# Attention, layer norms, banded memory mixing and top-two mixture of experts

A Trainium2 kernel in raw Bass, and a series of changes to it. Each change is traced through the code, then its result is given.

The kernel works on 32 tiles of 128 tokens in a software pipeline: at step `s` the engines handle different tiles, offset by `S_AV`, `S_MIX` and the other lags. For each tile the tensor engine attends, mixes with two weight matrices and calls `memory`, which adds a banded product of the current tile and, where `t % TB > 0`, the previous one, held in the three slots of `z_hi` and `z_lo`. For most tiles the previous tile's part comes from its last 32 rows, which the sync engine copies into the two slots of `z_end`, counted on `z_ended`. Routing then scatters each token's row to two expert lists in `slots_d`, and a second phase loads those rows in 20 groups of four, applies the experts and sends the results to `out`. Five instruction streams run side by side, and only counting semaphores order them.

## The inputs

The reference program's inputs, by name, type and shape:

~~~text
x: float32 [4, 256, 32, 32]
L0_conv_wq: float32 [32, 256]
L0_conv_bq: float32 [32]
L0_conv_wk: float32 [32, 256]
L0_conv_bk: float32 [32]
L0_conv_wv: float32 [256, 256]
L0_conv_bv: float32 [256]
L0_conv_gamma: float32 [1]
L1_attn_W1: float32 [256, 256]
L1_attn_W2: float32 [256, 256]
L1_attn_bias: float32 [256]
L1_ffn_expert_sel: float32 [32, 256]
L1_ffn_keys: float32 [32, 256, 64]
L1_ffn_values: float32 [32, 64, 256]
~~~

## The kernel

This version passes the check below. Parts that the changes do not touch are left out, as marked.

~~~python
import concourse.bass as bass
from concourse import mybir
from contextlib import ExitStack
F32 = mybir.dt.float32
F32R = mybir.dt.float32r
BF16 = mybir.dt.bfloat16
I32 = mybir.dt.int32
U32 = mybir.dt.uint32
ALU = mybir.AluOpType
ACT = mybir.ActivationFunctionType
AX = mybir.AxisListType
P = 128
B, C, H, W = 4, 256, 32, 32
HW = H * W
N = B * HW
TB = HW // P
NT = N // P
CH = C // P
QK = C // 8
WT = P // H
KB = W // WT
REACH = 32
NE, HID = 32, 64
CAP = N + P
ROW = C + 4
ID, WEIGHT, MEAN = C, C + 1, C + 2
HALF = P // 2
SLOT_TILES = (2 * N // HALF + NE) // 2
MIN_FULL = (2 * N - NE * (P - 1)) // P
GROUP = 4
NB = 4
XB = 8
EARLY = 3
SUMS = 4
SUM_ROWS = 8
TAIL_ROWS = 6
IN_PLACE = N - TAIL_ROWS * P
BLK = 8
LN_EPS = 1e-5
PB = NE * (HALF // BLK) // P
PR = NE * BLK // P
FILL_WARM = 6
DRAIN_WARM = 3
PLAN_WARM = 8
FIRST_WARM = 9
WARM = 14
PADROW = 2 * N
S_AV, S_TURN, S_MIX, S_NORM2, S_ROUTE, S_POS, S_SEND = 1, 2, 3, 4, 5, 6, 7
LAST = S_SEND
RB = 5
END_COPY = 7
LAST_FULL = 4
Q_STEP, K_STEP = 2, 3
def attention_moe(nc, x_cm, x_tok, wqk4, bqk4, wvT, bv, gamma, w1, w2, bias, selT, keys, values, out):
    slots_d = nc.dram_tensor("slot_rows", [NE * CAP + P, ROW], F32, kind="Internal").ap()
    with ExitStack() as ctx:
        def sb(name, shape, dt=F32):
            return ctx.enter_context(nc.sbuf_tensor(name, shape, dt))
        def ps(name, shape, dt=F32):
            return ctx.enter_context(nc.psum_tensor(name, shape, dt))
        def sem(name):
            return ctx.enter_context(nc.semaphore(name))
# ... lines 63 to 73 left out
        ident = sb("ident", [P, P])
        band = sb("band", [P, 2 * P])
        band_r = sb("band_r", [P, 2 * P], F32R)
        upper = sb("upper", [P, P], BF16)
        ones_b = sb("ones_b", [P, P], BF16)
# ... lines 79 to 89 left out
        xc = xc_or_xin[:, 0:2 * CH * HW].rearrange("p (b a n) -> p b a n", b=2, a=CH)
        q_s = sb("q_s", [P, 2, TB, H])
        k_s = sb("k_s", [P, 2, WT, KB, W])
        k_once = sb("k_once", [P, KB * W])
# ... lines 94 to 101 left out
        squares = sb("squares", [P, C])
        eps_col = sb("eps_col", [P, 1])
        mv1 = sb("mv1", [P, 2, 2])
        rstd1 = sb("rstd1", [P, 2, 3])
        u1 = sb("u1", [P, 2, C])
        uT_hi = sb("uT_hi", [P, 2, CH, P], F32R)
        uT_lo = sb("uT_lo", [P, 2, CH, P], F32R)
        z_hi = sb("z_hi", [P, 3, C], F32R)
        z_lo = sb("z_lo", [P, 3, C], F32R)
        z_end = sb("z_end", [P, 2, C], F32R)
        band_end = sb("band_end", [P, P], F32R)
        t2 = sb("t2", [P, NT, C])
        w12 = t2[:, NT - 2 * CH:].rearrange("p (s a) n -> p s a n", s=2)
        w12_as = t2[:, NT - 2 * CH:].rearrange("p (s a) n -> p a s n", s=2)
        mv2 = sb("mv2", [P, 2, 2])
        rstd2 = sb("rstd2", [P, 2, 3])
        rows = sb("rows", [P, RB, 2, ROW])
        u2T = sb("u2T", [P, 2, CH, P])
        ex = sb("ex", [P, 2, NE])
        ex1 = sb("ex1", [P, 2, NE])
# ... lines 122 to 128 left out
        picked = sb("picked", [P, 2, 2, NE])
        slot = sb("slot", [P, RB, 2], I32)
        full_i = sb("full_i", [P, NE], I32)
        lists = sb("lists", [P, 3, NE])
# ... lines 133 to 166 left out
        xin_far = t2[:, far:].rearrange("p t n -> p (t n)")[:, 0:(XB - NB) * GROUP * ROW].rearrange(
            "p (b k r) -> p b k r", b=XB - NB, k=GROUP)
        dest = sb("dest", [P, 2 * NB, GROUP], I32)
        wgt = sb("wgt", [P, 2 * NB, GROUP])
# ... lines 171 to 181 left out
        X = ps("X", [P, 2048])
        bank = [X[:, i * 512:(i + 1) * 512] for i in range(4)] + [ps(f"bank{i}", [P, 512])[:, :] for i in range(4, 8)]
        E = X.rearrange("p (w c) -> p w c", w=WT)[:, :, 0:KB * W]
# ... lines 185 to 190 left out
        v_p = bank[7][:, C:2 * C]
        first_k_p, first_q_p = [bank[4], bank[5]], bank[6][:, 0:TB * H]
        first_v_p = [bank[i][:, C:2 * C] for i in (7, 4, 5, 6)]
        BEFORE_E, BEFORE_SUM, BEFORE_E1 = 1, 3, 4
# ... lines 195 to 198 left out
        H_half = [bank[2 + b].rearrange("p (k n) -> p k n", k=GROUP) for b in range(2)]
        Y_p = [[bank[i + side].rearrange("p (k n) -> p k n", k=GROUP // 2) for side in range(2)] for i in (6, 4)]
        ld_wqk, ld_bqk, ld_first = sem("ld_wqk"), sem("ld_bqk"), [sem(f"ld_first{c}") for c in range(2)]
        ld_wv, ld_wmix, ld_bcast, ld_keys = sem("ld_wv"), sem("ld_wmix"), sem("ld_bcast"), sem("ld_keys")
        ld_xc = [sem(f"ld_xc{i}") for i in range(2)]
        ld_xt = [sem(f"ld_xt{i}") for i in range(4)]
        pick_step, next_step, spare_done, warm_ready = sem("pick_step"), sem("next_step"), sem("spare_done"), sem("warm_ready")
        const_raw, const_done, gbv_done = sem("const_raw"), sem("const_done"), sem("gbv_done")
        k_spread = sem("k_spread")
        q_mm, k_mm, q_out, k_out, v_mm, v_out = sem("q_mm"), sem("k_mm"), sem("q_out"), sem("k_out"), sem("v_mm"), sem("v_out")
        e_mm, max_done, centred, exp_done = sem("e_mm"), sem("max_done"), sem("centred"), sem("exp_done")
        sum_done, inv_done, prob_done, av_mm = sem("sum_done"), sem("inv_done"), sem("prob_done"), sem("av_mm")
        t1_done, mv1_done, ve1_done = sem("t1_done"), sem("mv1_done"), sem("ve1_done")
        rstd1_done, u1_done, t1b_done = sem("rstd1_done"), sem("u1_done"), sem("t1b_done")
        w_hi_done, w_lo_done, uT_hi_done = sem("w_hi_done"), sem("w_lo_done"), sem("uT_hi_done")
        uT_mm, uT_lo_done, hz_mm, h_mm, t2_done = sem("uT_mm"), sem("uT_lo_done"), sem("hz_mm"), sem("h_mm"), sem("t2_done")
        band_done, z_hi_done, z_lo_done = sem("band_done"), sem("z_hi_done"), sem("z_lo_done")
        z_ended, end_clear = [sem(f"z_ended{i}") for i in range(2)], sem("end_clear")
        mv2_done, ve2_done, rstd2_done = sem("mv2_done"), sem("ve2_done"), sem("rstd2_done")
        u2_done, u2_copied, u2T_mm, u2T_out = sem("u2_done"), sem("u2_copied"), sem("u2T_mm"), sem("u2T_out")
        lg_mm, ex_done, ex1_done, sig_done = sem("lg_mm"), sem("ex_done"), sem("ex1_done"), sem("sig_done")
        top_done, topi_done, hot_done = sem("top_done"), sem("topi_done"), sem("hot_done")
        hotb_done, pos_mm, seen_done, spot_done = sem("hotb_done"), sem("pos_mm"), sem("seen_done"), sem("spot_done")
        picked_done, slot_done, cols_done = sem("picked_done"), sem("slot_done"), sem("cols_done")
        scattered = [sem(f"scattered{i}") for i in range(RB)]
        cnt_mm, plan, padr_done = sem("cnt_mm"), sem("plan"), sem("padr_done")
        sched_done, sched_mm, sched_out = sem("sched_done"), sem("sched_mm"), sem("sched_out")
        ld_rows = [sem(f"ld_rows{i}") for i in range(XB)]
        nmr1_done, nmr2_done, pads_done = sem("nmr1_done"), sem("nmr2_done"), sem("pads_done")
        mean_done, rebuilt = sem("mean_done"), sem("rebuilt")
# ... lines 229 to 234 left out
        def after(eng, s, n):
            if n > 0:
                eng.wait_ge(s, n)
        def loaded(eng, regs, words, largest):
            eng.reg_load(regs, words)
            return [eng.snap(r, min_val=0, max_val=largest) for r in regs]
        GROUPS = SLOT_TILES // GROUP
        NO_PAD_GROUPS = MIN_FULL // GROUP
        WHOLE_GROUPS = (2 * N - NE * HALF) // P // GROUP
        def parts(n):
            return 1 if n < WHOLE_GROUPS else 2
        def rows_loaded(n):
            return 16 * GROUP * sum(parts(m) for m in range(n % XB, n + 1, XB))
        def row_buffer(n):
            return xin[:, n % XB] if n % XB < NB else xin_far[:, n % XB - NB]
        def tail_rows(r):
            return out[r * N + IN_PLACE:(r + 1) * N, :].rearrange("(p k) e -> p (k e)", k=TAIL_ROWS)
        def tail_half(i):
            return slice(i * TAIL_ROWS * C // 2, (i + 1) * TAIL_ROWS * C // 2)
        def sent_before(n):
            return 16 * GROUP * (n // NB)
        def side_of(k):
            return slice((k % 2) * HID, (k % 2 + 1) * HID)
        def entries(what, n):
            at = n * 2 * GROUP
            part = 2 * what + at // P
            return sched_i[part:part + 1, at % P:at % P + 2 * GROUP]
        def proj_work(s):
            b, j = s // TB + 1, s % TB
            return (b, j) if s >= 0 and b < B else None
        def end_copied(t):
            return 0 <= t < NT - LAST_FULL and t % TB < TB - 1
        def ends_copied(t):
            return len([n for n in range(t % 2, t + 1, 2) if end_copied(n)])
        def k_made(b):
            return 2 + b
        def tile(s, lag):
            return s - lag if 0 <= s - lag < NT else None
        def tiles(s, lag):
            if lag not in (S_MIX, S_NORM2, S_ROUTE):
                return [s - lag] if 0 <= s - lag < NT else []
            if s - lag == NT - 2:
                return [NT - 2, NT - 1]
            return [s - lag] if 0 <= s - lag < NT - 2 else []
        def hz_at(t):
            return bank[1 + t % 2] if t >= NT - 2 else hz_p
        def u2T_at(t):
            return bank[3][:, 0:C].rearrange("p (a n) -> p a n", a=CH) if t == NT - 1 else t2_p
        def pos_at():
            return bank[0][:, C:C + NE]
        def h_at(t):
            return hz_at(t)[:, 0:C]
        def z_at(t):
            return hz_at(t)[:, C:2 * C]
        def xc_loads(b):
            return 16 * (b // 2 + b % 2)
        def v_no(b, j):
            return b * KB + j
        def v_at(b, j):
            return bank[4][:, C:2 * C] if (b, j) == (1, 0) else v_p
        block = ctx.enter_context(nc.Block())
        @block.sync
        def _(sp):
# ... lines 298 to 309 left out
            sp.dma_start(w12[:, 1], w2.rearrange(half, p=P)).then_inc(ld_wmix, 16)
            sp.dma_start(sels[:, :, :], selT.rearrange(half, p=P)).then_inc(ld_wmix, 16)
            def spread_k(b):
                sp.wait_ge(k_out, k_made(b))
                after(sp, e_mm, TB * (b - 1))
                for c in range(WT):
                    for g in range(WT):
                        sp.dma_start(k_s[c * QK:(c + 1) * QK, b % 2, g].rearrange("p j v -> p (j v)"),
                                     k_once[g * QK:(g + 1) * QK, :]).then_inc(k_spread, 16)
            def copy_end(t):
                sp.wait_ge(z_lo_done, t + 1)
                after(sp, h_mm, t)
                for part, z in enumerate((z_hi, z_lo)):
                    sp.dma_start(z_end[part * REACH:(part + 1) * REACH, t % 2, :].bitcast(F32),
                                 z[P - REACH:P, t % 3, :].bitcast(F32)).then_inc(z_ended[t % 2], 16)
            for t in range(NT):
                if t == 4:
                    sp.dma_start(keys_s[:, :, :, :], keys.rearrange("(a p) e h -> p a e h", p=P)).then_inc(ld_keys, 16)
                    for side in range(2):
                        sp.dma_start(values_s[side * HID:(side + 1) * HID, :, :], values).then_inc(ld_keys, 16)
                if t >= 4:
                    sp.wait_ge(t1_done, t - 3)
                sp.dma_start(xt[:, t % 4, :], x_tok[t * P:(t + 1) * P, :]).then_inc(ld_xt[t % 4], 16)
                if end_copied(t - END_COPY):
                    copy_end(t - END_COPY)
                if t % TB == TB - 1 and t // TB + 1 < B:
                    spread_k(t // TB + 1)
                b = t // TB + 2
                if t % TB == 4 and 2 <= b < B:
                    sp.wait_ge(v_mm, v_no(b - 2, KB - 1) + 1)
                    sp.wait_ge(q_mm, b - 1)
                    sp.wait_ge(k_mm, k_made(b - 2))
                    sp.dma_start(xc[:, b % 2, :, :],
                                 x_cm[:, b * HW:(b + 1) * HW].rearrange(half, p=P)).then_inc(ld_xc[b % 2], 16)
            for t in range(NT - END_COPY, NT):
                if end_copied(t):
                    copy_end(t)
            sp.wait_ge(const_done, 1)
            sp.dma_start(slots_d[NE * CAP:NE * CAP + P, :], pad_rows[:, 0, :]).then_inc(spare_done, 16)
            sp.wait_ge(spare_done, 16)
            sp.wait_ge(sched_out, 1)
            starts = [sp.alloc_register(f"start{k}") for k in range(2 * GROUP)]
            def load_group(n):
                start = loaded(sp, starts, entries(1, n), NE * CAP)
                if n == 0:
                    for i in range(RB):
                        sp.wait_ge(scattered[i], 2 * 16 * len(range(i, NT, RB)))
                if n == NB:
                    sp.wait_ge(u2_copied, NT)
                if n >= XB:
                    sp.wait_ge(cols_out, 2 * (n - XB) + 2)
                    sp.wait_ge(rebuilt, n - XB + 1)
                for k in range(GROUP):
                    if parts(n) == 1:
                        sp.dma_start(row_buffer(n)[:, k, :], slots_d[bass.ds(start[2 * k], P), :]).then_inc(ld_rows[n % XB], 16)
                    else:
                        for r in range(2):
                            sp.dma_start(row_buffer(n)[r * HALF:(r + 1) * HALF, k, :],
                                         slots_d[bass.ds(start[2 * k + r], HALF), :]).then_inc(ld_rows[n % XB], 16)
            for n in range(GROUPS):
                if n == NO_PAD_GROUPS:
                    sp.wait_ge(pads_done, 16 * (PB + PR))
                load_group(n)
            for i in range(NB):
# ... lines 374 to 380 left out
        def _(pool):
            g = nc.gpsimd
            g.memset(ident[:, :], 0.0).then_inc(const_raw, 1)
            g.memset(upper[:, :], 1.0).then_inc(const_raw, 1)
            g.iota(band[:, :], pattern=[[1, 2 * P]], base=0, channel_multiplier=-1,
                   allow_small_or_imprecise_dtypes=True).then_inc(const_raw, 1)
            g.memset(pad_rows[:, :, :], 0.0).then_inc(const_raw, 1)
# ... lines 388 to 393 left out
            g.iota(iota_e[:, :, :], pattern=[[0, 3], [1, NE]], base=0, channel_multiplier=0, allow_small_or_imprecise_dtypes=True)
            g.iota(ebase[:, :], pattern=[[CAP, NE]], base=0, channel_multiplier=0, allow_small_or_imprecise_dtypes=True)
            g.iota(entry[:, :], pattern=[[P, 2]], base=0, channel_multiplier=1, allow_small_or_imprecise_dtypes=True)
            g.iota(at_row[:, :], pattern=[[HALF * P, 2]], base=0, channel_multiplier=HALF, allow_small_or_imprecise_dtypes=True)
            g.memset(rowt[:, 3 * NE:3 * NE + 1], float(NE * CAP))
            g.memset(next_e[:, :, :], 1.0).then_inc(next_step, 1)
            pool.wait_ge(next_step, 1)
            g.memset(next_e[:, 0:2, NE - 1:NE], 1.0 - NE)
            g.memset(next_e[:, 2:3, NE - 1:NE], 0.0).then_inc(next_step, 1)
            for cols, pick, per in ((PB, pick_b, HALF // BLK), (PR, pick_r, BLK)):
                g.memset(pick[:, :, :], 1.0).then_inc(pick_step, 1)
            for n, (cols, pick, per) in enumerate(((PB, pick_b, HALF // BLK), (PR, pick_r, BLK))):
                pool.wait_ge(pick_step, 2 + 2 * n)
                g.affine_select(out=pick[:, :, :], in_=pick[:, :, :], compare_op=ALU.is_ge, fill=0.0, base=0,
                                pattern=[[P, cols], [-per, NE]], channel_multiplier=1).then_inc(pick_step, 1)
                pool.wait_ge(pick_step, 3 + 2 * n)
                g.affine_select(out=pick[:, :, :], in_=pick[:, :, :], compare_op=ALU.is_ge, fill=0.0, base=per - 1,
                                pattern=[[-P, cols], [per, NE]], channel_multiplier=-1).then_inc(pick_step, 1)
            g.iota(ebase_b[:, 0, :], pattern=[[CAP // BLK - HALF // BLK, NE]], base=0, channel_multiplier=0,
                   allow_small_or_imprecise_dtypes=True)
            g.iota(ebase_b[:, 1, :], pattern=[[CAP // BLK, NE]], base=0, channel_multiplier=0,
# ... lines 415 to 432 left out
            def layer_norm_factors(t, mv_t, rstd, used, ve_done, rstd_done, nmr_done):
                pool.wait_ge(ve_done, t + 1)
                after(pool, used, t - 1)
                g.tensor_tensor(rstd[:, t % 2, 1:2], rstd[:, t % 2, 0:1], half_neg[:, :], ALU.pow).then_inc(rstd_done, 1)
                pool.wait_ge(rstd_done, t + 1)
                g.tensor_scalar(rstd[:, t % 2, 2:3], mv_t[:, 0:1], rstd[:, t % 2, 1:2], -1.0 / C,
                                ALU.mult, ALU.mult).then_inc(nmr_done, 1)
            def scatter_rows(t, r):
                g.indirect_dma_start(
                    out=slots_d, out_offset=bass.IndirectOffsetOnAxis(ap=slot[:, t % RB, r:r + 1], axis=0),
                    in_=rows[:, t % RB, r, :], in_offset=None).then_inc(scattered[t % RB], 16)
            def add_bias(t):
                if t == 0:
                    pool.wait_ge(ld_bcast, 48)
                pool.wait_ge(t1_done, t + 1)
                after(pool, t2_done, t - 2)
                g.tensor_tensor(t1b[:, t % 3], t1[:, t % 3], biasb[:, :], ALU.add).then_inc(t1b_done, 1)
            def rows_complete(t):
                pool.wait_ge(slot_done, t + 1)
                pool.wait_ge(cols_done, t + 1)
            def send(t):
                rows_complete(t)
                scatter_rows(t, 0)
                scatter_rows(t, 1)
            def scale_by_sums(t):
                pool.wait_ge(inv_done, t + 1)
                g.tensor_tensor(prob[:, t % 2], prob[:, t % 2],
                                ginv[:, t % 2].unsqueeze(2).to_broadcast([P, WT * KB, W]), ALU.mult).then_inc(prob_done, 1)
            def first_factors(t):
                layer_norm_factors(t, mv1[:, t % 2], rstd1, u1_done, ve1_done, rstd1_done, nmr1_done)
            def second_factors(t):
                layer_norm_factors(t, mv2[:, t % 2], rstd2, u2_copied, ve2_done, rstd2_done, nmr2_done)
# ... lines 465 to 478 left out
            def first_row(t):
                rows_complete(t)
                scatter_rows(t, 0)
            def second_row(t):
                scatter_rows(t, 1)
# ... lines 484 to 503 left out
            def fill_block(c):
                g.indirect_dma_start(
                    out=blocks_d, out_offset=bass.IndirectOffsetOnAxis(ap=pad_b_i[:, c:c + 1], axis=0),
                    in_=pad_rows[:, :, :].rearrange("p k c -> p (k c)"), in_offset=None,
                    bounds_check=NE * CAP // BLK - 1, oob_is_err=False).then_inc(pads_done, 16)
            def fill_row(c):
                g.indirect_dma_start(
                    out=slots_d, out_offset=bass.IndirectOffsetOnAxis(ap=pad_r_i[:, c:c + 1], axis=0),
                    in_=pad_rows[:, 0, :], in_offset=None,
                    bounds_check=NE * CAP - 1, oob_is_err=False).then_inc(pads_done, 16)
            for c in range(PR):
                fill_row(c)
            def send_group(n):
                pool.wait_ge(cols_out, 2 * n + 2)
                for k in range(GROUP):
                    pool.wait_ge(y_out, GROUP * n + k + 1)
                    g.indirect_dma_start(
                        out=out, out_offset=bass.IndirectOffsetOnAxis(ap=dest[:, n % (2 * NB), k:k + 1], axis=0),
                        in_=yb[:, n % NB, k, :], in_offset=None,
                        bounds_check=2 * N - 1, oob_is_err=False).then_inc(y_sent[n % NB], 16)
            pool.wait_ge(ld_rows[1], rows_loaded(1))
            for c in range(PB):
                fill_block(c)
# ... lines 527 to 535 left out
        def _(act):
            a = nc.scalar
            def q_evac(b, src):
                act.wait_ge(q_mm, b + 1)
                after(act, e_mm, TB * (b - 1))
                a.activation(q_s[:, b % 2].rearrange("p t h -> p (t h)"), src, ACT.Identity, bias=bqk[:, 1:2]).then_inc(q_out, 1)
            def k_evac(b):
                act.wait_ge(k_mm, k_made(b))
                after(act, k_spread, 16 * WT * WT * (b - 1))
                a.activation(k_once.rearrange("p (j v) -> p j v", j=KB), qk_p.rearrange("p (v j) -> p j v", j=KB), ACT.Identity, bias=bqk[:, 0:1]).then_inc(k_out, 1)
# ... lines 546 to 549 left out
            def first_norm(t):
                act.wait_ge(nmr1_done, t + 1)
                after(act, uT_mm, t - 1)
                a.activation(u1[:, t % 2], t1[:, t % 3], ACT.Identity, bias=rstd1[:, t % 2, 2:3],
                             scale=rstd1[:, t % 2, 1:2]).then_inc(u1_done, 1)
            def squared(x, mv_t, rstd_t, t, x_done, rstd_done, mv_done, ve_done):
                act.wait_ge(x_done, t + 1)
                after(act, ve_done, t)
                a.activation(squares[:, :], x, ACT.Square, bias=mv_t[:, 0:1], scale=-float(C),
                             accum_out=mv_t[:, 1:2]).then_inc(mv_done, 1)
                act.wait_ge(mv_done, t + 1)
                after(act, rstd_done, t - 1)
                a.activation(rstd_t[:, 0:1], mv_t[:, 1:2], ACT.Identity, bias=eps_col[:, 0:1], scale=1.0 / C ** 3).then_inc(ve_done, 1)
            def first_squares(t):
                squared(t1[:, t % 3], mv1[:, t % 2], rstd1[:, t % 2], t, t1_done, rstd1_done, mv1_done, ve1_done)
            def second_squares(t):
                squared(t2[:, t], mv2[:, t % 2], rstd2[:, t % 2], t, t2_done, rstd2_done, mv2_done, ve2_done)
            def turned(t):
                act.wait_ge(uT_mm, t + 1)
                after(act, hz_mm, t - 1)
                a.activation(uT_hi[:, t % 2], uT_p, ACT.Copy).then_inc(uT_hi_done, 1)
            def z_high(t):
                act.wait_ge(hz_mm, t + 1)
                after(act, h_mm, t - 1)
                if end_copied(t - 3):
                    act.wait_ge(z_ended[(t - 3) % 2], 32 * ends_copied(t - 3))
                a.activation(z_hi[:, t % 3], z_at(t), ACT.Copy).then_inc(z_hi_done, 1)
            def second_turned(t):
                act.wait_ge(u2T_mm, t + 1)
                after(act, lg_mm, t - 1)
                a.activation(u2T[:, t % 2], u2T_at(t), ACT.Copy).then_inc(u2T_out, 1)
            def logits_exp(t):
                act.wait_ge(lg_mm, t + 1)
                after(act, ex1_done, t - 1)
                a.activation(ex[:, t % 2], lg_p, ACT.Exp, scale=-1.0).then_inc(ex_done, 1)
            def second_copy(t):
                a.activation(rows[:, t % RB, 1, 0:C], t2[:, t], ACT.Identity, bias=rstd2[:, t % 2, 2:3],
                             scale=rstd2[:, t % 2, 1:2]).then_inc(u2_copied, 1)
            def second_norm(t):
                act.wait_ge(nmr2_done, t + 1)
                after(act, scattered[t % RB], 32 * (t // RB))
                a.activation(rows[:, t % RB, 0, 0:C], t2[:, t], ACT.Identity, bias=rstd2[:, t % 2, 2:3],
                             scale=rstd2[:, t % 2, 1:2]).then_inc(u2_done, 1)
            def second_factors_kept(t):
                a.activation(rows[:, t % RB, 0, MEAN + 1:MEAN + 2], rstd2[:, t % 2, 0:1], ACT.Copy,
                             scale=rstd2[:, t % 2, 1:2])
                a.activation(rows[:, t % RB, 0, MEAN:MEAN + 1], mv2[:, t % 2, 0:1], ACT.Copy, scale=1.0 / C).then_inc(mean_done, 1)
            def columns_written(t):
                a.activation(rows[:, t % RB, :, ID], out_ids[:, t, :], ACT.Copy)
                act.wait_ge(top_done, t + 1)
                a.activation(rows[:, t % RB, :, WEIGHT], top[:, t % 4, 0:2], ACT.Copy).then_inc(cols_done, 1)
            for s in range(NT):
                for t in tiles(s, S_MIX):
# ... lines 603 to 612 left out
                    columns_written(t)
                for t in tiles(s, S_NORM2):
                    second_squares(t)
                for t in tiles(s, S_ROUTE):
                    logits_exp(t)
                if s == 0:
                    act.wait_ge(ld_wmix, 48)
                    a.activation(w12_hi[:, :, :, :], w12_as, ACT.Copy).then_inc(w_hi_done, 1)
                    act.wait_ge(const_done, 1)
                    for side in range(2):
                        a.activation(band_end[side * REACH:(side + 1) * REACH, :], band[P - REACH:P, P:2 * P], ACT.Copy)
                    a.activation(band_r[:, :], band[:, :], ACT.Copy).then_inc(band_done, 1)
                work = proj_work(s)
                if work and work[1] == Q_STEP:
                    q_evac(work[0], qk_p)
                elif work and work[1] == K_STEP:
                    k_evac(work[0])
                for t in tiles(s, S_NORM2):
                    second_norm(t)
                for t in tiles(s, S_MIX):
# ... lines 633 to 679 left out
            def transposed(n):
                for q in range(2):
                    act.wait_ge(T_mm, 2 * n + q + 1)
                    if n >= 2:
                        act.wait_ge(H_mm, n - 1)
                    a.activation(uT[:, n % 2, 2 * q:2 * q + 2], T_p[q], ACT.Copy).then_inc(T_out, 1)
            def residual(n):
                after(act, y_sent[n % NB], sent_before(n))
                act.wait_ge(ld_rows[n % XB], rows_loaded(n))
                for k in range(GROUP):
                    done = a.activation(yb[:, n % NB, k, :], row_buffer(n)[:, k, 0:C], ACT.Identity,
                                        bias=row_buffer(n)[:, k, MEAN:MEAN + 1], scale=row_buffer(n)[:, k, MEAN + 1:MEAN + 2])
                done.then_inc(rebuilt, 1)
            experts = [act.alloc_register(f"keys_expert{k}") for k in range(2 * GROUP)]
            def keys_copied(n):
                expert = loaded(act, experts, entries(0, n), NE - 1)
                if n >= 2:
                    act.wait_ge(H_mm, n - 1)
                for k in range(GROUP):
                    for r in range(parts(n)):
                        into = kk_two[:, n % 2, k // 2] if parts(n) == 1 else kk_half[:, n % 2, k]
                        done = a.activation(into[:, :, side_of(k if parts(n) == 1 else r)], keys_s[:, :, bass.ds(expert[2 * k + r], 1), :].rearrange(
                            "p a e n -> p a (e n)"), ACT.Copy)
                done.then_inc(keys_out, 1)
            act.wait_ge(sched_out, 1)
            act.wait_ge(ld_keys, 48)
            keys_copied(0)
            transposed(0)
            for n in range(EARLY):
                residual(n)
                keys_copied(n + 1)
                transposed(n + 1)
            transposed(EARLY + 1)
            for n in range(EARLY, GROUPS):
                if n + 1 < GROUPS:
# ... lines 715 to 725 left out
        def _(dve):
            v = nc.vector
            def first_k_evac(c):
                dve.wait_ge(k_mm, c + 1)
                v.tensor_scalar(k_s[:, 0, :, :, c * W // 2:(c + 1) * W // 2],
                                first_k_p[c].rearrange("p (v j g) -> p g j v", g=WT, j=KB),
                                bqk[:, 0:1], None, ALU.add).then_inc(k_out, 1)
            def v_evac(b, j):
                dve.wait_ge(v_mm, v_no(b, j) + 1)
                after(dve, av_mm, TB * (b - 1))
                src = first_v_p[j % len(first_v_p)] if b == 0 else v_at(b, j)
                v.scalar_tensor_tensor(out=vT[:, b % 2, j, :], in0=src, scalar=gam[:, 0:1], in1=gbv[:, :],
                                       op0=ALU.mult, op1=ALU.add).then_inc(v_out, 1)
            v.memset(warm[:, :], 0.0).then_inc(warm_ready, 1)
            v.memset(z_end[2 * REACH:P, :, :].bitcast(F32), 0.0)
            v.memset(band_end[2 * REACH:P, :].bitcast(F32), 0.0).then_inc(end_clear, 1)
            dve.wait_ge(ld_bqk, 16)
            for c in range(2):
                first_k_evac(c)
            def z_low(t):
                dve.wait_ge(z_hi_done, t + 1)
                v.tensor_tensor(z_lo[:, t % 3], z_at(t), z_hi[:, t % 3].bitcast(F32), ALU.subtract).then_inc(z_lo_done, 1)
            def first_sum(t):
                dve.wait_ge(av_mm, t + 1)
                dve.wait_ge(ld_xt[t % 4], 16 * (t // 4 + 1))
                after(dve, t1b_done, t - 2)
                after(dve, u1_done, t - 2)
                after(dve, nmr1_done, t - 1)
                v.scalar_tensor_tensor(out=t1[:, t % 3], in0=av_p, scalar=1.0, in1=xt[:, t % 4], op0=ALU.mult, op1=ALU.add,
                                       accum_out=mv1[:, t % 2, 0:1]).then_inc(t1_done, 1)
            def turned_low(t):
                dve.wait_ge(uT_hi_done, t + 1)
                v.tensor_tensor(uT_lo[:, t % 2], uT_p, uT_hi[:, t % 2].bitcast(F32), ALU.subtract).then_inc(uT_lo_done, 1)
            def second_sum(t):
                dve.wait_ge(h_mm, t + 1)
                dve.wait_ge(t1b_done, t + 1)
                after(dve, mean_done, t - 1)
                v.scalar_tensor_tensor(out=t2[:, t], in0=h_at(t), scalar=1.0, in1=t1b[:, t % 3], op0=ALU.mult, op1=ALU.add,
                                       accum_out=mv2[:, t % 2, 0:1]).then_inc(t2_done, 1)
            def chosen(t):
                dve.wait_ge(topi_done, t + 1)
                v.tensor_tensor(hot[:, t % 2], iota_e[:, 0:2, :], topi[:, t % 2, 0:2].unsqueeze(2).to_broadcast([P, 2, NE]),
                                ALU.is_equal).then_inc(hot_done, 1)
            def both_chosen(t):
                dve.wait_ge(hot_done, t + 1)
                after(dve, pos_mm, t - 1)
                v.tensor_tensor(hotb[:, t % 2], hot[:, t % 2, 0], hot[:, t % 2, 1], ALU.add).then_inc(hotb_done, 1)
            def place(t):
                dve.wait_ge(pos_mm, t + 1)
                v.tensor_tensor(spot[:, t % 2], pos_at(), ebase[:, :], ALU.add).then_inc(spot_done, 1)
                if t < NT - 1:
                    v.tensor_tensor(seen[:, :], seen[:, :], hotb[:, t % 2], ALU.add).then_inc(seen_done, 1)
            def entry_rows(t):
                dve.wait_ge(spot_done, t + 1)
                v.tensor_tensor(picked[:, t % 2], hot[:, t % 2],
                                spot[:, t % 2].unsqueeze(1).to_broadcast([P, 2, NE]), ALU.mult).then_inc(picked_done, 1)
            def rows_of_slots(t):
                dve.wait_ge(picked_done, t + 1)
                after(dve, scattered[t % RB], 32 * (t // RB))
                with nc.allow_low_precision(reason="a sum of whole numbers below 2**24, written as int32"):
                    v.tensor_reduce(slot[:, t % RB], picked[:, t % 2], AX.X, ALU.add).then_inc(slot_done, 1)
            for s in range(NT):
                work = proj_work(s - 1)
# ... lines 789 to 844 left out
            def place_rows(t):
                place(t)
                entry_rows(t)
                rows_of_slots(t)
            def plus_one(t):
                dve.wait_ge(ex_done, t + 1)
                v.tensor_scalar(ex1[:, t % 2], ex[:, t % 2], 1.0, None, ALU.add).then_inc(ex1_done, 1)
            def sigmoid(t):
                dve.wait_ge(ex1_done, t + 1)
                v.reciprocal(sig[:, t % 2], ex1[:, t % 2]).then_inc(sig_done, 1)
            def two_best(t):
                dve.wait_ge(sig_done, t + 1)
                after(dve, cols_done, t - 3)
                v.max(top[:, t % 4], sig[:, t % 2]).then_inc(top_done, 1)
            def best_places(t):
                dve.wait_ge(top_done, t + 1)
                v.max_index(topi[:, t % 2], top[:, t % 4], sig[:, t % 2]).then_inc(topi_done, 1)
            def last_bias(t):
                dve.wait_ge(t1b_done, NT - S_MIX)
                dve.wait_ge(t1_done, t + 1)
                after(dve, t2_done, t - 2)
                v.tensor_tensor(t1b[:, t % 3], t1[:, t % 3], biasb[:, :], ALU.add).then_inc(t1b_done, 1)
# ... lines 867 to 994 left out
            def hidden(n):
# ... lines 996 to 998 left out
                for r in range(2):
                    side = side_of(r)
                    if parts(n) == 1:
                        v.tensor_scalar(hT[side, n % 2], H_two[n % 2][side, :, r, :], 0.0, None, ALU.max).then_inc(hid_out, 1)
                    else:
                        tokens = slice(r * HALF, (r + 1) * HALF)
                        v.tensor_scalar(hT_half[side, n % 2, :, tokens], H_half[n % 2][side, :, tokens], 0.0, None,
                                        ALU.max).then_inc(hid_out, 1)
            def columns(n):
                dve.wait_ge(ld_rows[n % XB], rows_loaded(n))
                after(dve, y_sent[n % NB], sent_before(n - NB))
                v.tensor_copy(dest[:, n % (2 * NB), :], row_buffer(n)[:, :, ID]).then_inc(cols_out, 1)
                v.tensor_copy(wgt[:, n % (2 * NB), :], row_buffer(n)[:, :, WEIGHT]).then_inc(cols_out, 1)
            def weighted(n):
                dve.wait_ge(cols_out, 2 * n + 2)
# ... lines 1014 to 1031 left out
            for i in range(RB):
                dve.wait_ge(scattered[i], 2 * 16 * len(range(i, NT, RB)))
            values_copied(0)
            for n in range(EARLY):
# ... lines 1036 to 1053 left out
        def _(pe):
            m = nc.tensor
            def first_k_proj(c):
                for a in range(CH):
                    mm = m.matmul(first_k_p[c], wqk[:, a, 0:4 * QK], xc[:, 0, a, c * 512:(c + 1) * 512],
                                  start=(a == 0), stop=(a == CH - 1))
                mm.then_inc(k_mm, 1)
            def k_proj(b):
                for a in range(CH):
                    tokens = xc[:, b % 2, a, :].rearrange("p (v j g) -> p g v j", g=WT, j=KB)
                    for g in range(WT):
                        mm = m.matmul(qk_p[g * QK:(g + 1) * QK, :], wqk[:, a, 0:QK], tokens[:, g],
                                      start=(a == 0), stop=(a == CH - 1))
                mm.then_inc(k_mm, 1)
            def q_proj(b, dst):
                for a in range(CH):
                    tokens = xc[:, b % 2, a, :].rearrange("p (t w h) -> p w t h", w=WT, h=H)
                    for c in range(WT):
                        mm = m.matmul(dst[c * QK:(c + 1) * QK, :], wqk[:, a, 4 * QK:5 * QK], tokens[:, c],
                                      start=(a == 0), stop=(a == CH - 1))
                mm.then_inc(q_mm, 1)
            def v_proj(b, j, dst):
                if b > 0 and j == 0:
                    pe.wait_ge(ld_xc[b % 2], xc_loads(b))
                terms = [(xc[:, b % 2, a, j * P:(j + 1) * P], wv[:, a, :]) for a in range(CH)]
                for i, (x, w) in enumerate(terms):
                    mm = m.matmul(dst, x, w, start=(i == 0), stop=(i == len(terms) - 1))
                mm.then_inc(v_mm, 1)
# ... lines 1082 to 1135 left out
            def mix(t):
                pe.wait_ge(uT_lo_done, t + 1)
                if t < NT - 2:
                    after(pe, t2_done, t)
                else:
                    pe.wait_ge(centred, NT)
                pe.wait_ge(w_lo_done, 1)
                terms = [(u, w, a) for a in range(CH) for u, w in ((uT_hi, w12_hi), (uT_hi, w12_lo), (uT_lo, w12_hi))]
                for i, (u, w, a) in enumerate(terms):
                    mm = m.matmul(hz_at(t), u[:, t % 2, a, :], w[:, a].rearrange("p s n -> p (s n)"),
                                  start=(i == 0), stop=(i == len(terms) - 1))
                mm.then_inc(hz_mm, 1)
            def second_turn(t):
                pe.wait_ge(u2_done, t + 1)
                if t < NT - 1:
                    after(pe, u2T_out, t)
                    after(pe, ex_done, t)
                else:
                    pe.wait_ge(centred, NT)
                for a in range(CH):
                    mm = m.transpose(u2T_at(t)[:, a, :], rows[:, t % RB, 0, a * P:(a + 1) * P], ident[:, :])
                mm.then_inc(u2T_mm, 1)
            def memory(t):
                pe.wait_ge(z_lo_done, t + 1)
                pe.wait_ge(band_done, 1)
                terms = [(band_r[:, 0:P], z[:, t % 3, :]) for z in (z_hi, z_lo)]
                if end_copied(t - 1):
                    pe.wait_ge(end_clear, 1)
                    pe.wait_ge(z_ended[(t - 1) % 2], 32 * ends_copied(t - 1))
                    terms.append((band_end[:, :], z_end[:, (t - 1) % 2, :]))
                elif t % TB > 0:
                    terms += [(band_r[:, P:2 * P], z[:, (t - 1) % 3, :]) for z in (z_hi, z_lo)]
                for i, (b_, z) in enumerate(terms):
                    mm = m.matmul(h_at(t), b_, z, start=False, stop=(i == len(terms) - 1), skip_group_check=True)
                mm.then_inc(h_mm, 1)
            def logits(t):
                pe.wait_ge(u2T_out, t + 1)
                after(pe, ex_done, t)
                for a in range(CH):
                    mm = m.matmul(lg_p, u2T[:, t % 2, a, :], sels[:, a, :], start=(a == 0), stop=(a == CH - 1))
                mm.then_inc(lg_mm, 1)
            def attend(t):
                b = t // TB
                pe.wait_ge(prob_done, t + 1)
                pe.wait_ge(v_out, min(t + 1 + TB, B * KB) if t > 0 else KB)
                after(pe, t1_done, t)
                pr = prob[:, t % 2].rearrange("p (j w) v -> p j (w v)", w=WT)
                for j in range(KB):
                    mm = m.matmul(av_p, pr[:, j, :], vT[:, b % 2, j, :], start=(j == 0), stop=(j == KB - 1))
                mm.then_inc(av_mm, 1)
            def turn(t):
                pe.wait_ge(u1_done, t + 1)
                after(pe, uT_lo_done, t)
                for a in range(CH):
                    mm = m.transpose(uT_p[:, a, :], u1[:, t % 2, a * P:(a + 1) * P], ident[:, :])
                mm.then_inc(uT_mm, 1)
            for s in range(NT):
# ... lines 1193 to 1208 left out
                work = proj_work(s)
                if work and work[1] in (Q_STEP, K_STEP):
                    b, j = work
                    after(pe, uT_lo_done, s - S_TURN)
# ... lines 1213 to 1232 left out
            def kept_warm(n):
                pe.wait_ge(t1_done, NT)
                for _ in range(n):
                    m.matmul(bank[7], ones_b[:, :], warm[:, :], start=True, stop=True)
# ... lines 1237 to 1272 left out
            def transposes(n):
                pe.wait_ge(ld_rows[n % XB], rows_loaded(n))
                for q in range(2):
                    if n >= 1:
# ... lines 1277 to 1323 left out
def kernel(**inputs):
# ... lines 1325 to 1329 left out
    laid = {
# ... lines 1331 to 1333 left out
        "bqk4": np.stack([np.tile(a["L0_conv_bk"], 4), np.tile(a["L0_conv_bq"], 4)], axis=1),
# ... lines 1335 to 1346 left out
    args = [nc.dram_tensor(k, v.shape, mybir.dt.from_np(v.dtype), kind="ExternalInput").ap() for k, v in laid.items()]
    args.append(nc.dram_tensor("out", [2 * N, C], F32, kind="ExternalOutput").ap())
# ... lines 1349 to 1353 left out
~~~

## The check

Each version is built for the chip and then run in the instruction-level simulator with its race detector on. The run must end, and the outputs must be finite and agree with the reference within bounds. A version can fail by a data race (a PSUM bank conflict among them), a semaphore race, a deadlock, NaN or inf, wrong values, a read of memory that it has not written, or a refusal by the build. The simulator fills memory that was never written with NaN and refuses most reads of bytes that still belong to an earlier tile.

## Change 1, to the kernel above

~~~diff
--- before.py
+++ after.py
@@ -48,8 +48,6 @@
 S_AV, S_TURN, S_MIX, S_NORM2, S_ROUTE, S_POS, S_SEND = 1, 2, 3, 4, 5, 6, 7
 LAST = S_SEND
 RB = 5
-END_COPY = 7
-LAST_FULL = 4
 Q_STEP, K_STEP = 2, 3
 def attention_moe(nc, x_cm, x_tok, wqk4, bqk4, wvT, bv, gamma, w1, w2, bias, selT, keys, values, out):
     slots_d = nc.dram_tensor("slot_rows", [NE * CAP + P, ROW], F32, kind="Internal").ap()
@@ -262,10 +260,6 @@
         def proj_work(s):
             b, j = s // TB + 1, s % TB
             return (b, j) if s >= 0 and b < B else None
-        def end_copied(t):
-            return 0 <= t < NT - LAST_FULL and t % TB < TB - 1
-        def ends_copied(t):
-            return len([n for n in range(t % 2, t + 1, 2) if end_copied(n)])
         def k_made(b):
             return 2 + b
         def tile(s, lag):
@@ -316,12 +310,6 @@
                     for g in range(WT):
                         sp.dma_start(k_s[c * QK:(c + 1) * QK, b % 2, g].rearrange("p j v -> p (j v)"),
                                      k_once[g * QK:(g + 1) * QK, :]).then_inc(k_spread, 16)
-            def copy_end(t):
-                sp.wait_ge(z_lo_done, t + 1)
-                after(sp, h_mm, t)
-                for part, z in enumerate((z_hi, z_lo)):
-                    sp.dma_start(z_end[part * REACH:(part + 1) * REACH, t % 2, :].bitcast(F32),
-                                 z[P - REACH:P, t % 3, :].bitcast(F32)).then_inc(z_ended[t % 2], 16)
             for t in range(NT):
                 if t == 4:
                     sp.dma_start(keys_s[:, :, :, :], keys.rearrange("(a p) e h -> p a e h", p=P)).then_inc(ld_keys, 16)
@@ -330,8 +318,6 @@
                 if t >= 4:
                     sp.wait_ge(t1_done, t - 3)
                 sp.dma_start(xt[:, t % 4, :], x_tok[t * P:(t + 1) * P, :]).then_inc(ld_xt[t % 4], 16)
-                if end_copied(t - END_COPY):
-                    copy_end(t - END_COPY)
                 if t % TB == TB - 1 and t // TB + 1 < B:
                     spread_k(t // TB + 1)
                 b = t // TB + 2
@@ -341,9 +327,6 @@
                     sp.wait_ge(k_mm, k_made(b - 2))
                     sp.dma_start(xc[:, b % 2, :, :],
                                  x_cm[:, b * HW:(b + 1) * HW].rearrange(half, p=P)).then_inc(ld_xc[b % 2], 16)
-            for t in range(NT - END_COPY, NT):
-                if end_copied(t):
-                    copy_end(t)
             sp.wait_ge(const_done, 1)
             sp.dma_start(slots_d[NE * CAP:NE * CAP + P, :], pad_rows[:, 0, :]).then_inc(spare_done, 16)
             sp.wait_ge(spare_done, 16)
@@ -571,8 +554,6 @@
             def z_high(t):
                 act.wait_ge(hz_mm, t + 1)
                 after(act, h_mm, t - 1)
-                if end_copied(t - 3):
-                    act.wait_ge(z_ended[(t - 3) % 2], 32 * ends_copied(t - 3))
                 a.activation(z_hi[:, t % 3], z_at(t), ACT.Copy).then_inc(z_hi_done, 1)
             def second_turned(t):
                 act.wait_ge(u2T_mm, t + 1)
@@ -619,8 +600,6 @@
                     act.wait_ge(ld_wmix, 48)
                     a.activation(w12_hi[:, :, :, :], w12_as, ACT.Copy).then_inc(w_hi_done, 1)
                     act.wait_ge(const_done, 1)
-                    for side in range(2):
-                        a.activation(band_end[side * REACH:(side + 1) * REACH, :], band[P - REACH:P, P:2 * P], ACT.Copy)
                     a.activation(band_r[:, :], band[:, :], ACT.Copy).then_inc(band_done, 1)
                 work = proj_work(s)
                 if work and work[1] == Q_STEP:
@@ -737,8 +716,6 @@
                 v.scalar_tensor_tensor(out=vT[:, b % 2, j, :], in0=src, scalar=gam[:, 0:1], in1=gbv[:, :],
                                        op0=ALU.mult, op1=ALU.add).then_inc(v_out, 1)
             v.memset(warm[:, :], 0.0).then_inc(warm_ready, 1)
-            v.memset(z_end[2 * REACH:P, :, :].bitcast(F32), 0.0)
-            v.memset(band_end[2 * REACH:P, :].bitcast(F32), 0.0).then_inc(end_clear, 1)
             dve.wait_ge(ld_bqk, 16)
             for c in range(2):
                 first_k_evac(c)
@@ -1158,13 +1135,8 @@
             def memory(t):
                 pe.wait_ge(z_lo_done, t + 1)
                 pe.wait_ge(band_done, 1)
-                terms = [(band_r[:, 0:P], z[:, t % 3, :]) for z in (z_hi, z_lo)]
-                if end_copied(t - 1):
-                    pe.wait_ge(end_clear, 1)
-                    pe.wait_ge(z_ended[(t - 1) % 2], 32 * ends_copied(t - 1))
-                    terms.append((band_end[:, :], z_end[:, (t - 1) % 2, :]))
-                elif t % TB > 0:
-                    terms += [(band_r[:, P:2 * P], z[:, (t - 1) % 3, :]) for z in (z_hi, z_lo)]
+                sides = [(band_r[:, 0:P], t)] + ([(band_r[:, P:2 * P], t - 1)] if t % TB > 0 else [])
+                terms = [(b_, z[:, n % 3, :]) for b_, n in sides for z in (z_hi, z_lo)]
                 for i, (b_, z) in enumerate(terms):
                     mm = m.matmul(h_at(t), b_, z, start=False, stop=(i == len(terms) - 1), skip_group_check=True)
                 mm.then_inc(h_mm, 1)
~~~

The change removes the copying of tile ends into `z_end` and the building of `band_end`, so `memory` always takes the previous tile's part from `z_hi` and `z_lo` through `band_r`. Two things are to be checked: whether `z_high`'s wait on `h_mm` alone keeps each slot of `z_hi` and `z_lo` until `memory` has read it, and whether no remaining line needs the removed helpers, constants or increments.

`z_high(t)` writes slot `t % 3` behind `after(act, h_mm, t - 1)`. That slot held tile `t - 3`, read by `memory(t - 3)` as its own tile and by `memory(t - 2)` as the previous one. `h_mm` at `t - 1` counts `memory(0)` to `memory(t - 2)`, and the Trainium skill's TensorE page states that matmuls complete in program order, so the increment on the last matmul covers both reads. `z_low(t)` waits for `z_hi_done` at `t + 1`, so its write of `z_lo` follows the same count. Each slot is kept until it has been read.

`band_r` is copied over all 2 * P columns before `band_done` is 1, so `band_r[:, P:2 * P]` is written. `band_end` held the last 32 rows of those columns, so the full product includes its terms; the kernel before the change already takes this full product for tiles 29 to 31, where `end_copied(t - 1)` is false and `t % TB` is above 0.

`END_COPY` served the two `copy_end` calls; `end_copied` and `ends_copied` served those calls, `z_high` and `memory`. All go together. `end_clear` loses its memset and its wait in `memory` at once, while `warm_ready` and `band_done` stay on surviving instructions. No wait loses its increment.

Verdict: it passes the check.

Result: the version passed the check.

## Change 2, to the kernel above

~~~diff
--- before.py
+++ after.py
@@ -341,9 +341,6 @@
                     sp.wait_ge(k_mm, k_made(b - 2))
                     sp.dma_start(xc[:, b % 2, :, :],
                                  x_cm[:, b * HW:(b + 1) * HW].rearrange(half, p=P)).then_inc(ld_xc[b % 2], 16)
-            for t in range(NT - END_COPY, NT):
-                if end_copied(t):
-                    copy_end(t)
             sp.wait_ge(const_done, 1)
             sp.dma_start(slots_d[NE * CAP:NE * CAP + P, :], pad_rows[:, 0, :]).then_inc(spare_done, 16)
             sp.wait_ge(spare_done, 16)
~~~

The change deletes the sync engine's loop after the tile loop that called `copy_end` for the tiles from `NT - END_COPY` on. Two things are to be checked: whether the `copy_end` calls left in the tile loop bring `z_ended` to every value that `memory` and `z_high` wait for, and whether `z_end` holds the end of tile `t - 1` whenever `memory(t)` reads it.

The tile loop calls `copy_end(t - END_COPY)` for `t` up to 31, so it copies tiles up to 24. `end_copied` holds for `t` below 28 with `t % TB` below 7, so tiles 25, 26 and 27 were served by the deleted loop. The odd tiles left are 1, 3, 5, 9, 11, 13, 17, 19 and 21: nine copies of 32 bring `z_ended[1]` to 288. `memory(25)` needs 13 * 32 = 416 on `z_ended[0]`, which the thirteen even tiles supply. `memory(26)` needs `32 * ends_copied(25)` = 320 on `z_ended[1]`, and the tensor engine parks.

`h_mm` therefore stays at 26. `second_sum(26)` waits for 27, so `t2_done` stays at 26; `second_squares(26)` cannot issue, `ve2_done` stays at 26, and `second_factors(26)` waits for 27 on the pool. The sync engine has no `copy_end` left to break the chain.

Slot 1 of `z_end` was last written for tile 21, so `memory(26)` would take the end of the wrong tile. The wait stands before that read, so the outcome is a deadlock rather than wrong values.

Verdict: it deadlocks.

Result: the version deadlocked.

~~~text
DeadlockException: Deadlock detected!
simulate(): machine quiescent with 11 timeline(s) still parked — deadlock:
  Core 0: PE is stuck at I-10167 (Matmult, kernel.py:1166): z_ended1 (Sem154) is 288 and must be >= 320. Everything found on this core that adds to it has run; SP I-260 (DMACopy, kernel.py:323) is the last in program order.
  Core 0: SP is stuck at I-279 (TensorLoad, kernel.py:239): sched_out (Sem187) is 0 and must be >= 1. DVE I-6575 (TensorCopy, kernel.py:965) would add 1, but comes 167 instructions after I-6287, where DVE is stuck.
  Core 0: PL is stuck at I-1865 (EventSemaphore, just before kernel.py:433): ve2_done (Sem157) is 26 and must be >= 27. ACT I-3415 (Activation, kernel.py:559) would add 1, but comes 11 instructions after I-3399, where ACT is stuck; 5 more instructions would add to it.
[cut]
~~~

## Change 3, to the kernel above

~~~diff
--- before.py
+++ after.py
@@ -619,8 +619,6 @@
                     act.wait_ge(ld_wmix, 48)
                     a.activation(w12_hi[:, :, :, :], w12_as, ACT.Copy).then_inc(w_hi_done, 1)
                     act.wait_ge(const_done, 1)
-                    for side in range(2):
-                        a.activation(band_end[side * REACH:(side + 1) * REACH, :], band[P - REACH:P, P:2 * P], ACT.Copy)
                     a.activation(band_r[:, :], band[:, :], ACT.Copy).then_inc(band_done, 1)
                 work = proj_work(s)
                 if work and work[1] == Q_STEP:
~~~

The change deletes the two scalar-engine copies that write the first `2 * REACH` partitions of `band_end` from `band`. Two things are to be checked: whether every partition of `band_end` that the matmul in `memory` reads is written by some remaining instruction, and whether `band_done` and `end_clear` together still order every write of `band_r` and `band_end` before `memory` reads them.

`memory(1)` is the first call with `end_copied(t - 1)` true, and it appends the pair `(band_end[:, :], z_end[:, (t - 1) % 2, :])`. The matmul takes `band_end` as its stationary operand over all 128 partitions. The one write of it that remains in the printed code is `v.memset(band_end[2 * REACH:P, :].bitcast(F32), 0.0)`, which covers partitions 64 to 127. The deleted copies, for `side` 0 and 1, wrote partitions 0 to 31 and 32 to 63. Those 64 partitions are therefore read without having been written.

`band_done` still comes from the copy of `band_r`, and `end_clear` from the memset of `band_end`, so `memory(1)` runs after both of those writes. `z_end` is complete as well: `copy_end(0)` fills partitions 0 to 63 of slot 0 and the other memset clears 64 to 127. Every wait in `memory(1)` is met, so nothing stops the tensor engine before the bad read.

The third term of `memory(1)` reads the unwritten half of `band_end`. Nothing has written those partitions when the matmul reads them, so the simulator refuses the read.

Verdict: it reads memory that it has not written, or goes out of bounds.

Result: the version read memory that it had not written, or went out of bounds.

~~~text
RuntimeError: Attempt to read data for sbuf tensor band_end (id: 53) accessed memory that's partially uninitialized
~~~
